# Selective-scan layer, latent attention and ternary feed-forward, with layer norms

A Trainium2 kernel in raw Bass, and a series of changes to it. Each change is traced through the code, then its result is given.

The opening phase runs a list of PE jobs, each into a pair of PSUM banks. A job waits on `act_free` or `dve_free` for the release of the job that held its pair before. After step 0, which is one product with `cb0`, comes a scan over seven steps of sixteen states. In it the Pool forms exponents in `dA`, ACT takes their `Exp` into four PSUM banks, the DVE updates `H`, ACT weighs each state into the four-slot ring `hc`, and the PE sums the states into bank 4. After the scan, PE, ACT, DVE and Pool run attention and the quantized feed-forward as software-pipelined slots of four head groups per step. Counting semaphores such as `h_s`, `hc_s` and `y_s` order every hand-over between engines, and also results passed between instructions of one engine.

## The inputs

The reference program's inputs, by name, type and shape:

~~~text
x: float32 [8, 128, 256]
ctx_512: float32 [8, 128, 64]
L0_attn_in_proj_w: float32 [1024, 256]
L0_attn_conv_w: float32 [512, 4]
L0_attn_x_proj_w: float32 [160, 512]
L0_attn_dt_proj_w: float32 [512, 128]
L0_attn_dt_proj_b: float32 [512]
L0_attn_A_log: float32 [512, 16]
L0_attn_D: float32 [512]
L0_attn_out_proj_w: float32 [256, 512]
L0_xattn_Wq: float32 [2048, 256]
L0_xattn_w_kc_q: float32 [16, 128, 192]
L0_xattn_w_kc_kv: float32 [16, 128, 64]
L0_xattn_W_qr: float32 [16, 192, 64]
L0_xattn_W_kr: float32 [16, 64, 64]
L0_xattn_Wo: float32 [256, 2048]
L0_ffn_w_up: float32 [512, 256]
L0_ffn_w_down: float32 [256, 512]
~~~

## The kernel

This version passes the check below. Parts that the changes do not touch are left out, as marked.

~~~python
from contextlib import ExitStack
import numpy as np
import concourse.bass as bass
from concourse import mybir
F32 = mybir.dt.float32
BF16 = mybir.dt.bfloat16
ALU = mybir.AluOpType
ACT = mybir.ActivationFunctionType
AX = mybir.AxisListType
P = 128
T = 8
DM = 256
DI = 512
NST = 16
CONV = 4
RANK = 128
NH = 16
DQ = 192
HQ = DQ // 2
DC = 64
FF = 512
TOK = T * P
KM = DM // P
CI = DI // P
SA = 2
AG = NST // SA
NA = 4
RING = 4
WRING = 4
MRING = 2 * (DM + DQ)
BEHIND = 3
PE_SIDE = (4, 8, 12, 15)
ACT_SIDE = (11, 15, NST + 2, NST + 6)
G = 4
HG = NH // G
QC = HG * HQ // P
LN_EPS = 1e-5
Q_EPS = 1e-5
QB = 127.0
ROUND = 1.5 * 2.0 ** 23
# ... lines 41 to 43 left out
def need(eng, sem, count):
    if isinstance(count, int) and count <= 0:
        return
    eng.wait_ge(sem, count)
def decoder_layer(nc, x_fm, x_tiles, wx, wz, conv_w, w_xp, w_dt, b_dt, a_log, d_skip, w_out,
                  w_q, w_kcq, w_qr, w_kr, w_kckv, w_o, ctx_kv, w_up, w_dn,
                  ident_c, rope_q, rope_kv, had, zeros, out, zs_dram, ud_dram, x1_dram, a_dram):
    with ExitStack() as stack:
        def sb(name, shape, dt=F32):
            return stack.enter_context(nc.sbuf_tensor(name, shape, dt))
        def sem(name):
            return stack.enter_context(nc.semaphore(name))
        ps = stack.enter_context(nc.psum_tensor("ps", [P, 8, 512], F32))
# ... lines 57 to 105 left out
        U = reg_b[:, 0:4096].rearrange("p (c n) -> p c n", c=CI)
        E = reg_b[:, 4096:6144].rearrange("p (s n) -> p s n", s=2)
# ... lines 108 to 124 left out
        H = reg_b[:, 0:NST * DI].rearrange("p (n d) -> p n d", n=NST)
# ... lines 126 to 209 left out
        for job in jobs:
            before[job] = held.get(slot_of[job])
            held[slot_of[job]] = job
        def pair(job):
            return ps[:, 2 * slot_of[job]:2 * slot_of[job] + 2, :]
        def flat(job):
            return pair(job).rearrange("p a n -> p (a n)")
        def side_bank(job):
            return ps[:, 5 + 2 * (side_pos[job] % 2), :]
        scores_of = ps[:, 3:6:2, 0:256].rearrange("p e (i n) -> p e i n", i=2)
        context_of = ps[:, 7, 256:512]
        block = stack.enter_context(nc.Block())
        @block.sync
        def _(sp):
            sp.dma_start(wx_s, wx).then_inc(ld["wx"], 16)
            sp.dma_start(xT[:, :, 0:512], x_fm[:, :, 0:512]).then_inc(ld["xT"], 16)
            sp.dma_start(a_c, a_log.rearrange("n d -> (n d)").rearrange("(p j) -> p j", p=P)).then_inc(ld["alog"], 16)
            sp.dma_start(xT[:, :, 512:TOK], x_fm[:, :, 512:TOK]).then_inc(ld["xT2"], 16)
            sp.dma_start(convw_s[:, :, :], conv_w).then_inc(ld["convw"], 16)
            sp.dma_start(wz_s, wz).then_inc(ld["wz"], 16)
            sp.dma_start(ident[:, :], ident_c).then_inc(ld["consts"], 16)
            sp.dma_start(dsk_s[:, :], d_skip).then_inc(ld["dsk"], 16)
            sp.dma_start(wxp_s, w_xp).then_inc(ld["xp"], 16)
            sp.dma_start(wdt_s, w_dt).then_inc(ld["xp"], 16)
            sp.dma_start(wup_raw, w_up).then_inc(ld["ffw"], 16)
            sp.dma_start(wdn_raw, w_dn).then_inc(ld["ffw"], 16)
            sp.wait_ge(ae_s, 1)
            sp.dma_start(a_dram.rearrange("n d -> (n d)").rearrange("(p j) -> p j", p=P), a_c).then_inc(a_out, 16)
# ... lines 238 to 248 left out
            def store_gates(p):
                sp.wait_ge(act_free, freed[("Z", p)][1])
                sp.dma_start(zs_dram[:, :, p * P:(p + 1) * P].rearrange("t d b -> d t b"),
                             zs_st[:, p % 2, :].rearrange("p (t b) -> p t b", t=T)).then_inc(z_out[p % 2], 16)
            def store_skip(p):
                sp.wait_ge(act_free, freed[("UD", p)][1])
                sp.dma_start(ud_dram[2 * p:2 * p + 2].rearrange("t b d -> b t d"),
                             ud_st[:, p % 2, :].rearrange("p (t d) -> p t d", t=2)).then_inc(ud_out[p % 2], 16)
# ... lines 257 to 271 left out
            store_gates(3)
            sp.wait_ge(pe_job, pos[("Z", CI - 1)] + 1)
            sp.dma_start(nw_flat, zeros).then_inc(ld["zero"], 16)
            load_m(0)
            load_m(1)
            for o in z_out:
                sp.wait_ge(o, 16 * (CI // 2))
            for o in ud_out:
                sp.wait_ge(o, 16 * (T // 4))
# ... lines 281 to 300 left out
                    sp.dma_start(wqr_s, w_qr).then_inc(ld["wqr"], 16)
                    sp.dma_start(wkr_s, w_kr).then_inc(ld["wqr"], 16)
                for m in range(2, NH // 2):
                    if side_pos[("M", 2 * m - 3)] // per_step == t - 1 and side_pos[("M", 2 * m - 3)] % per_step >= 2:
                        load_m(m)
            sp.wait_ge(arg_s, AG * (T - 1))
            sp.wait_ge(da_s, NST * (T - 1))
            sp.dma_start(reg_a[:, 0:1536], rope_q).then_inc(ld_rope, 16)
            sp.dma_start(had_s, had).then_inc(ld_had, 16)
            sp.dma_start(wdn_again, w_dn).then_inc(ld_wdn, 16)
            store_x1(T - 1)
            sp.wait_ge(x1_out, 16 * T)
            def stage_x1(t):
                need(sp, ln2, 4 * t - 3)
                if isinstance(t, int) and t == 0:
                    sp.wait_ge(xa_s, 1)
                sp.dma_start(x1r, x1_dram[t]).then_inc(st_x1, 16)
            def store(t):
                sp.wait_ge(x3_s, t + 1)
# ... lines 320 to 327 left out
        def _(pe):
            def mm(o, l, r, start=True, stop=True):
                return pe.matmul(o, l, r, start=start, stop=stop)
            waited = set()
            def once(s, n):
                if (s.name, n) not in waited:
                    waited.add((s.name, n))
                    pe.wait_ge(s, n)
            for j, job in enumerate(jobs):
                kind, c = job
                if before[job]:
                    who, n = freed[before[job]]
                    pe.wait_ge(act_free if who == "act" else dve_free, n)
                o = pair(job)
                of = flat(job)
                if kind == "X":
                    once(ld["xT"], 16)
                    once(ld["wx"], 16)
                    for half in range(2):
                        if half:
                            once(ld["xT2"], 16)
# ... lines 349 to 363 left out
                elif kind == "BCT":
                    pe.wait_ge(dve_free, freed[("BC", 0)][1])
                    once(ld["consts"], 16)
                    for i in range(2):
# ... lines 368 to 430 left out
            Y = ps[:, 4, :]
# ... lines 432 to 434 left out
            def skip_sum(t):
                need(pe, y2_s, t)
                pe.wait_ge(st_u, 16 * (t + 1))
                for c in range(CI):
                    last = turn_onto(Y[:, c * P:(c + 1) * P], ud_t[:, c * P:(c + 1) * P], c == 0, False)
                last.then_inc(udm, 1)
            def state_sum(slot, count, last_state):
                pe.wait_ge(hc_s, count)
                for c in range(CI):
                    last = turn_onto(Y[:, c * P:(c + 1) * P], hc[:, slot, c * P:(c + 1) * P], False, last_state)
                last.then_inc(y_s, 1)
            def out_proj(t):
                pe.wait_ge(y2_s, t + 1)
                need(pe, x1_s, t)
                need(pe, x1Te, t)
                for c in range(CI):
                    mm(ps[:, 6, 0:DM], yT[:, c, :], w_out_s[:, c, :], c == 0, c == CI - 1)
                pe.wait_ge(st_x, 16 * (t + 1))
                for k in range(KM):
                    last = turn_onto(ps[:, 6, k * P:(k + 1) * P], x_t[:, k * P:(k + 1) * P], False, True)
                last.then_inc(op_s, 1)
            def turn_x1(t):
                pe.wait_ge(x1_s, t + 1)
                for k in range(KM):
                    last = pe.transpose(ps[:, 6, DM + k * P:DM + (k + 1) * P], x1[:, k * P:(k + 1) * P], ident[:, :])
                last.then_inc(x1Tm, 1)
            skip_sum(0)
            state_sum(0, 1, True)
            pe.wait_ge(ld["wout"], 16)
            for t in range(1, T):
                skip_sum(t)
                for n in range(NST):
                    state_sum((n + 1) % WRING, NST * (t - 1) + n + 2, n == NST - 1)
                    if n in PE_SIDE:
                        side_job(per_step * (t - 1) + PE_SIDE.index(n))
                    if n == 3:
                        out_proj(t - 1)
                    elif n == 11:
                        turn_x1(t - 1)
            pe.wait_ge(side_e, len(side))
            def project(t, g):
                k = G * t + g
# ... lines 477 to 486 left out
            def to_latent(k, g):
                pe.wait_ge(radd, k + 1)
                need(pe, qev, k)
                Q = ps[:, 2, :]
# ... lines 491 to 494 left out
            def to_latent_halves(g):
                Q = ps[:, 2, :]
                for ab in range(2):
                    q = rq[:, g % 2, ab]
                    mm(Q[DC:P, 0:P], Nw[:, g, ab, 1, DC:P], q[:, 1, :], False, ab == 1)
                    last = mm(Q[0:DC, P:2 * P], Nw[:, g, ab, 2, 0:DC], q[:, 1, :], False, ab == 1)
                last.then_inc(qmm, 1)
            def scores(k, t, g):
                pe.wait_ge(qev, k + 1)
                need(pe, pexp, k)
                if g == 0:
                    pe.wait_ge(kts_s, t + 1)
                for i in range(2):
                    for e in range(2):
                        r = slice(e * DC, (e + 1) * DC)
                        last = mm(scores_of[:, e, i, :], qk[r, g % 2, i, :], kvT_step[r, :])
                last.then_inc(smm, 1)
            def turn_prob(k, g):
                pe.wait_ge(nrm, k + 1)
                need(pe, pte, k)
                for h in range(HG):
                    last = pe.transpose(ps[:, 4, h * P:(h + 1) * P], prob[:, g % 2, h, :], ident[:, :])
                last.then_inc(ptm, 1)
            def context(k, t, g):
                pe.wait_ge(pte, k + 1)
                need(pe, cte, k)
                if g == 0:
                    need(pe, ln2, 4 * t - 3)
                    pe.wait_ge(kvs_s, t + 1)
                for i in range(HG // 2):
                    for e in range(2):
                        last = mm(context_of[e * DC:(e + 1) * DC, i * P:(i + 1) * P], kv_step,
                                  probT[:, g % 2, 2 * i + e, :])
                last.then_inc(cxm, 1)
            tail = ps[:, 6, :]
            tail16 = tail.bitcast(BF16)
            def merge_heads(t):
                pe.wait_ge(cte, G * t + G)
                need(pe, ln2, 4 * t - 3)
                for i in range(NH // 2):
                    last = mm(ps[:, 7, 0:DM], ctxT[:, i, :], Pw[:, i, :], i == 0, i == NH // 2 - 1)
                last.then_inc(om, 1)
            def ffn(t, step):
                if step == 5:
                    pe.wait_ge(xh_s, t + 1)
                    need(pe, ln3, 4 * t - 3)
                    for k in range(KM):
                        last = pe.transpose(tail[:, k * P:(k + 1) * P], xh[:, k * P:(k + 1) * P], ident[:, :])
                    last.then_inc(t5m, 1)
                elif step == 6:
                    pe.wait_ge(t5e, t + 1)
                    for k in range(KM):
                        last = mm(tail[:, k * P:(k + 1) * P], x2T[:, k, :], had_s)
                    last.then_inc(t6m, 1)
                elif step == 7:
                    pe.wait_ge(q1_s, t + 1)
                    for k in range(KM):
                        last = pe.transpose(tail16[:, k * P:(k + 1) * P], qb16[:, k * P:(k + 1) * P],
                                            identb[:, :])
                    last.then_inc(t7m, 1)
                elif step == 8:
                    pe.wait_ge(t7e, t + 1)
                    for k in range(KM):
                        last = mm(tail, qT16[:, k, :], wupq[:, k, :], k == 0, k == KM - 1)
                    last.then_inc(t8m, 1)
                elif step == 9:
                    pe.wait_ge(lev2_s, t + 1)
                    for k in range(FF // P):
                        last = pe.transpose(tail[:, k * P:(k + 1) * P], hr[:, k * P:(k + 1) * P], ident[:, :])
                    last.then_inc(t9m, 1)
                elif step == 10:
                    pe.wait_ge(t9e, t + 1)
                    for k in range(FF // P):
                        last = mm(tail[:, k * P:(k + 1) * P], hT[:, k, :], had_s)
                    last.then_inc(t10m, 1)
                elif step == 11:
                    pe.wait_ge(q2_s, t + 1)
                    for k in range(FF // P):
                        last = pe.transpose(tail16[:, k * P:(k + 1) * P], qb16[:, k * P:(k + 1) * P],
                                            identb[:, :])
                    last.then_inc(t11m, 1)
                elif step == 12:
                    pe.wait_ge(t11e, t + 1)
                    for k in range(FF // P):
                        last = mm(tail[:, 0:DM], qT16[:, k, :], wdnq[:, k, :], k == 0, k == FF // P - 1)
                    last.then_inc(t12m, 1)
            def slots(t, proj, merge, ff, lag=True, scan_end=False):
                for g in range(G):
                    k = G * t + g
                    places = [{0: 7, 2: 8}, {0: 9, 2: 10}, {2: 11, 4: 12}, {0: 5, 2: 6}][g]
                    def ffn_at(place):
                        if place in places and (merge if g == 3 else ff):
                            ffn(t - 1 if g == 3 else t - 2, places[place])
                    if proj:
                        project(t, g)
                    if scan_end and g == 0:
                        out_proj(T - 1)
                    if scan_end and g == 1:
                        turn_x1(T - 1)
                    if merge and g == 2:
                        merge_heads(t - 1)
                    ffn_at(0)
                    latents = (lag or g >= 1) and (proj or g < 1)
                    weights = (lag or g >= 2) and (proj or g < 2)
                    if latents:
                        to_latent(k - 1, (g - 1) % G)
                    ffn_at(1)
                    if weights:
                        turn_prob(k - 2, (g - 2) % G)
                    ffn_at(2)
                    if latents:
                        to_latent_halves((g - 1) % G)
                    if weights:
                        context(k - 2, t if g >= 2 else t - 1, (g - 2) % G)
                    ffn_at(3)
                    if latents:
                        scores(k - 1, t if g >= 1 else t - 1, (g - 1) % G)
                    ffn_at(4)
            pe.wait_ge(cst, 3)
            slots(0, True, False, False, lag=False, scan_end=True)
            pe.wait_ge(ld_had, 16)
            slots(1, True, True, False)
            with pe.Fori(2, T) as t:
                slots(t, True, True, True)
            slots(T, False, True, True)
            slots(T + 1, False, False, True, lag=False)
        @block.scalar
        def _(act):
            def take(job):
                act.wait_ge(pe_job, pos[job] + 1)
            act.wait_ge(ld["alog"], 16)
            act.activation(a_c, a_c, ACT.Exp).then_inc(ae_s, 1)
            act.wait_ge(cst, 1)
            act.activation(spare, neghalf, ACT.Silu).then_inc(act_passed, 1)
            act.wait_ge(ld["convw"], 16)
            def last_tap(c):
                take(("X", c))
                act.activation(U[:, c, :], flat(("X", c)), ACT.Copy,
                               scale=convw_s[:, c, CONV - 1:CONV]).then_inc(tap3, 1)
            def gated(c):
                act.wait_ge(dve_free, freed[("X", c)][1])
                act.activation(U[:, c, :], U[:, c, :], ACT.Silu).then_inc(silu_s, 1)
            def gates(p):
# ... lines 638 to 649 left out
            take(("DTR", 0))
            act.activation(dtr, flat(("DTR", 0)), ACT.Copy).then_inc(act_free, 1)
            def step_pair(buf, p):
                return buf[:, 2 * p:2 * p + 2, :].rearrange("p t d -> p (t d)")
            def squares_of(p):
                e = E[:, p % 2, :]
                act.wait_ge(dve_free, freed[("DT", p)][1])
                need(act, delta_s, p - 1)
                act.activation(e, step_pair(delta_r, p), ACT.Abs).then_inc(abs_s, 1)
                act.wait_ge(abs_s, p + 1)
                act.activation(e, e, ACT.Exp, scale=-1.0).then_inc(exp_s, 1)
                act.wait_ge(exp_s, p + 1)
                for i in range(len(LOG1P)):
                    if p >= 1:
                        act.wait_ge(soft_s, 5 * (p - 1) + (5 if i == 0 else i + 1))
                    act.activation(squares[i], e, ACT.Square, bias=shift[:, i:i + 1]).then_inc(sqr_s, 1)
            def skips(p):
                take(("UD", p))
                if p >= 2:
                    act.wait_ge(ud_out[p % 2], 16)
                act.activation(ud_st[:, p % 2, :], flat(("UD", p)), ACT.Copy).then_inc(act_free, 1)
            def decay(t, n):
                act.wait_ge(arg_s, AG * (t - 1) + n // SA + 1)
                need(act, h_s, NST * (t - 1) + n + 1 - RING)
                if t == 1 and n == 0:
                    act.wait_ge(act_free, freed[("Z", CI - 1)][1])
                if t == 1 and n == 2:
                    act.wait_ge(dve_free, freed[("TU", T // 2 - 1)][1])
                act.activation(ps[:, n % RING, :], dA[:, n // SA % RING, n % SA, :], ACT.Exp,
                               scale=-1.0).then_inc(da_s, 1)
            def weigh(t, n):
                act.wait_ge(h_s, NST * (t - 1) + n + 1)
                need(act, y_s, NST * (t - 1) + n + 2 - WRING)
                s = NST + n
                act.activation(hc[:, (n + 1) % WRING, :], H[:, n, :], ACT.Copy,
                               scale=bc[:, t, s:s + 1]).then_inc(hc_s, 1)
            squares_of(0)
            skips(0)
            skips(1)
            squares_of(1)
            gates(0)
            gates(1)
            skips(2)
            skips(3)
# ... lines 694 to 697 left out
            act.wait_ge(cb_s, 2)
            act.wait_ge(dve_free, freed[("TU", 0)][1])
            act.activation(hc[:, 0, :], du_r[:, 0, :], ACT.Copy, scale=cb0).then_inc(hc_s, 1)
            def take_x1(t):
                act.wait_ge(x1Tm, t + 1)
                act.activation(x1T[:, :, bass.ts(t, P)],
                               ps[:, 6, DM:2 * DM].rearrange("p (k n) -> p k n", k=KM), ACT.Copy).then_inc(x1Te, 1)
            nv = Nw[:, :, :, :, :].rearrange("p g a c n -> p (g a) c n")
            lo, hi = slice(0, DC), slice(DC, P)
            pieces = {0: [((0, 96), 0, lo, lo), ((96, 128), 0, hi, hi)],
                      1: [((0, 64), 1, hi, lo), ((64, 128), 2, lo, hi)],
                      2: [((0, 32), 3, lo, lo), ((32, 64), 3, hi, hi), ((64, 128), 3, hi, hi)]}
            def take_side(j):
                job = side[j]
                kind, c = job
# ... lines 713 to 734 left out
            def scan_step(t, carried):
                for n in range(NST):
                    decay(t, n)
                    if n >= BEHIND:
                        weigh(t, n - BEHIND)
                    elif carried:
                        weigh(t - 1, NST + n - BEHIND)
                    if n in ACT_SIDE:
                        take_side(per_step * (t - 1) + ACT_SIDE.index(n))
                    if carried and NST + n in ACT_SIDE:
                        take_side(per_step * (t - 2) + ACT_SIDE.index(NST + n))
                take_x1(t - 1)
            for t in range(1, T):
                scan_step(t, t > 1)
            for n in range(BEHIND):
                weigh(T - 1, NST + n - BEHIND)
            for j in range(len(side) - sum(n >= NST for n in ACT_SIDE), len(side)):
                take_side(j)
            take_x1(T - 1)
            def take_q(k, g):
                act.wait_ge(qmm, k + 1)
                need(act, smm, k - 1)
                act.activation(qk[:, g % 2].rearrange("p i n -> p (i n)"), ps[:, 2, 0:256], ACT.Copy).then_inc(qev, 1)
            def soft(k, g):
                act.wait_ge(mx, k + 1)
                need(act, ptm, k - 1)
                for h in range(HG):
                    last = act.activation(prob[:, g % 2, h, :], scores_of[:, h % 2, h // 2, :], ACT.Exp,
                                          bias=negm[:, g % 2, h:h + 1], accum_out=sums[:, g % 2, h:h + 1])
                last.then_inc(pexp, 1)
            def take_prob(k, g):
                act.wait_ge(ptm, k + 1)
                need(act, cxm, k - 1)
                act.activation(probT[:, g % 2].rearrange("p h n -> p (h n)"), ps[:, 4, :], ACT.Copy).then_inc(pte, 1)
            def take_ctx(k, t, g):
                act.wait_ge(cxm, k + 1)
                if g == 0:
                    need(act, om, t)
                act.activation(ctxT[:, 2 * g:2 * g + 2, :].rearrange("p i n -> p (i n)"), context_of,
                               ACT.Copy).then_inc(cte, 1)
            tail = ps[:, 6, :]
            tail16 = tail.bitcast(BF16)
            def ffn(t, step):
                if step == 5:
                    act.wait_ge(t5m, t + 1)
                    act.activation(x2T.rearrange("p k n -> p (k n)"), tail[:, 0:256], ACT.Copy).then_inc(t5e, 1)
                elif step == 9:
                    act.wait_ge(t9m, t + 1)
                    act.activation(hT.rearrange("p k n -> p (k n)"), tail, ACT.Copy).then_inc(t9e, 1)
                elif step == 7:
                    act.wait_ge(t7m, t + 1)
                    act.activation(qT16[:, 0:KM, :].rearrange("p k n -> p (k n)"), tail16[:, 0:256],
                                   ACT.Copy).then_inc(t7e, 1)
                elif step == 8:
                    act.wait_ge(t8m, t + 1)
                    act.wait_ge(deq_s, 2 * t + 1)
                    act.activation(hr, tail, ACT.Relu, scale=deq).then_inc(relu_s, 1)
                    act.wait_ge(relu_s, t + 1)
                    act.activation(hr, hr, ACT.Square).then_inc(sq_s, 1)
                elif step == 11:
                    act.wait_ge(t11m, t + 1)
                    act.activation(qT16.rearrange("p k n -> p (k n)"), tail16[:, 0:512], ACT.Copy).then_inc(t11e, 1)
            def slots(t, proj, merge, ff, lag=True):
                for g in range(G):
                    k = G * t + g
                    if ff and g == 1:
                        ffn(t - 2, 9)
                    if ff and g == 0:
                        ffn(t - 2, 7)
                    if merge and g == 3:
                        ffn(t - 1, 5)
                    if (lag or g >= 2) and (proj or g < 2):
                        take_prob(k - 2, (g - 2) % G)
                    if (lag or g >= 1) and (proj or g < 1):
                        take_q(k - 1, (g - 1) % G)
                    if ff and g == 0:
                        ffn(t - 2, 8)
                    if ff and g == 2:
                        ffn(t - 2, 11)
                    if (lag or g >= 2) and (proj or g < 2):
                        take_ctx(k - 2, t if g >= 2 else t - 1, (g - 2) % G)
                    if (lag or g >= 1) and (proj or g < 1):
                        soft(k - 1, (g - 1) % G)
            slots(0, True, False, False, lag=False)
            slots(1, True, True, False)
            with act.Fori(2, T) as t:
                slots(t, True, True, True)
            slots(T, False, True, True)
            slots(T + 1, False, False, True, lag=False)
        @block.gpsimd
        def _(pool):
            for i, (a, _) in enumerate(LOG1P):
                pool.memset(shift[:, i:i + 1], -a)
            pool.memset(neghalf, -0.5).then_inc(cst, 1)
            pool.memset(ones[:, :], 1.0).then_inc(cst, 1)
            pool.wait_ge(ld["consts"], 16)
            pool.tensor_copy(identb[:, :], ident[:, :]).then_inc(cst, 1)
            pool.wait_ge(ld["dsk"], 16)
            for c in range(CI):
                pool.tensor_scalar(diag_d[:, c, :], ident[:, :], dsk_s[:, c:c + 1], None, ALU.mult).then_inc(diagd_s, 1)
            pool.wait_ge(ld["ctx"], 32)
            hd = DC // 2
# ... lines 837 to 849 left out
                if isinstance(t, int) and t == 1:
                    pool.wait_ge(ld[f"abc{g * SA // NA}"], 16)
                need(pool, da_s, NST * (t - 1) + SA * (g + 1 - RING))
                pool.sem_inc(pool_passed, 1)
                pool.tensor_tensor(dA[:, g % RING], delta_r[:, bass.ds(t, 1), :].to_broadcast([P, SA, DI]),
                                   Abc[:, g * SA:(g + 1) * SA, :], ALU.mult).then_inc(arg_s, 1)
            def rstd_of(v, r, s, n, o):
                pool.wait_ge(s, n)
                pool.tensor_tensor(r, v, neghalf, ALU.pow).then_inc(o, 1)
            pool.wait_ge(delta_s, T // 2)
            for o in ud_out:
                pool.wait_ge(o, 16 * (T // 4))
            def scan_step(t):
                for g in range(AG):
                    arg(t, g)
                rstd_of(veps, rstd, ln1, 3 * t, rs1)
            scan_step(1)
            with pool.Fori(2, T) as t:
                scan_step(t)
            rstd_of(veps, rstd, ln1, 3 * T, rs1)
            def rope_sum(k, g):
                pool.wait_ge(ropem, k + 1)
                need(pool, qmm, k - 1)
                pool.tensor_tensor(rq[:, g % 2].rearrange("p a c n -> p (a c n)"),
# ... lines 874 to 884 left out
            def step_kT(t):
# ... lines 886 to 889 left out
                pool.tensor_copy(kvT_step, kvT[:, bass.ds(t, 1), :].rearrange("p t n -> p (t n)")).then_inc(kts_s, 1)
            def slots(t, proj, merge, ff):
                for g in range(G):
                    if proj and g == 1:
                        step_kT(t)
                    if proj and g == 2:
                        step_kv(t)
                    if merge and g == 3:
                        keep_x2(t - 1)
                    if proj:
                        rope_sum(G * t + g, g)
                    if merge and g == 2:
                        rstd_of(veps2, rstd2, ln2, 4 * t, rs2)
                    if ff and g == 2:
                        rstd_of(veps2, rstd2, ln3, 4 * t - 4, rs3)
# ... lines 905 to 911 left out
        def _(dve):
            def take(job):
                dve.wait_ge(pe_job, pos[job] + 1)
# ... lines 915 to 934 left out
            dve.tensor_scalar(wsc, flat(("FF", 0))[:, 0:2], 1.0 / (FF * DM), Q_EPS, ALU.mult,
                              ALU.max).then_inc(dve_free, 1)
            dve.wait_ge(dve_free, freed[("FF", 0)][1])
            dve.reciprocal(rws, wsc).then_inc(ffs, 1)
            dve.wait_ge(ffs, 3)
            def ternary(i, raw, dst):
                n = 3 + 2 * i
                dve.tensor_scalar(raw, raw, rws[:, i:i + 1], -1.0, ALU.mult, ALU.max).then_inc(ffs, 1)
                dve.wait_ge(ffs, n + 1)
                dve.tensor_scalar(raw, raw, 1.0, ROUND, ALU.min, ALU.add).then_inc(ffs, 1)
                dve.wait_ge(ffs, n + 2)
                dve.tensor_scalar(dst.rearrange("p k n -> p (k n)"), raw, -ROUND, None, ALU.add).then_inc(ffq, 1)
            def biased(p):
                take(("DT", p))
                dve.tensor_tensor(delta_r[:, 2 * p:2 * p + 2, :], pair(("DT", p)),
                                  bdt_bc.to_broadcast([P, 2, DI]), ALU.add).then_inc(dve_free, 1)
            def step_pair(buf, p):
                return buf[:, 2 * p:2 * p + 2, :].rearrange("p t d -> p (t d)")
            def softplus(p):
                acc = squares[0]
                e = E[:, p % 2, :]
                for i, (_, b) in enumerate(LOG1P):
                    dve.wait_ge(sqr_s, len(LOG1P) * p + i + 1)
                    if i == 0:
                        dve.tensor_scalar(acc, acc, b * b, LOG1P_LEAD, ALU.add, ALU.mult).then_inc(soft_s, 1)
                    else:
                        dve.scalar_tensor_tensor(acc, squares[i], b * b, acc, ALU.add, ALU.mult).then_inc(soft_s, 1)
                    dve.wait_ge(soft_s, 5 * p + i + 1)
                dve.tensor_tensor(e, e, acc, ALU.mult).then_inc(soft_s, 1)
                dve.wait_ge(soft_s, 5 * p + 5)
                delta = step_pair(delta_r, p)
                dve.scalar_tensor_tensor(delta, delta, 0.0, e, ALU.max, ALU.add).then_inc(delta_s, 1)
            def step_inputs(p):
                take(("TU", p))
                dve.wait_ge(delta_s, p + 1)
                dve.tensor_tensor(step_pair(du_r, p), flat(("TU", p)), step_pair(delta_r, p), ALU.mult
                                  ).then_inc(dve_free, 1)
            dve.wait_ge(ld["bdt"], 16)
            ternary(0, wup_raw, wupq[:, :, :])
            biased(0)
            biased(1)
            biased(2)
            take(("BC", 0))
            dve.tensor_copy(bcT, flat(("BC", 0))[:, 0:2 * P]).then_inc(dve_free, 1)
            biased(3)
            take(("BCT", 0))
            dve.tensor_copy(bc[:, :, :].rearrange("p (j i) n -> p i j n", i=2),
                            flat(("BCT", 0))[:, 0:2 * P].rearrange("p (i j n) -> p i j n", i=2, n=2 * NST)
                            ).then_inc(dve_free, 1)
            softplus(0)
            dve.wait_ge(dve_free, freed[("BCT", 0)][1])
            dve.tensor_tensor(cb_n[:, :], bc[:, 0, 0:NST], bc[:, 0, NST:2 * NST], ALU.mult).then_inc(cb_s, 1)
            softplus(1)
            dve.wait_ge(cb_s, 1)
            dve.tensor_reduce(cb0, cb_n[:, :], AX.X, ALU.add).then_inc(cb_s, 1)
            step_inputs(0)
            softplus(2)
            step_inputs(1)
            softplus(3)
            step_inputs(2)
            step_inputs(3)
            dve.wait_ge(dve_free, freed[("TU", T // 2 - 1)][1])
            def step_du(t):
                return du_r[:, bass.ds(t, 1), :].rearrange("p t d -> p (t d)")
            def step_b(t, n):
                return bc[:, bass.ds(t, 1), n:n + 1].rearrange("p t n -> p (t n)")
            def state_decay(t, n):
                dve.wait_ge(da_s, NST * (t - 1) + n + 1)
                E_n = ps[:, n % RING, :]
                if isinstance(t, int) and t == 1:
                    dve.scalar_tensor_tensor(E_n, E_n, step_b(0, n), step_du(0), ALU.mult,
                                             ALU.mult).then_inc(dah_s, 1)
                    return
                dve.tensor_tensor(E_n, E_n, H[:, n, :], ALU.mult).then_inc(dah_s, 1)
            def state_add(t, n):
                dve.wait_ge(dah_s, NST * (t - 1) + n + 1)
                if not (isinstance(t, int) and t == 1):
                    dve.wait_ge(hc_s, NST * (t - 2) + n + 2)
                dve.scalar_tensor_tensor(H[:, n, :], step_du(t), step_b(t, n), ps[:, n % RING, :], ALU.mult,
                                         ALU.add).then_inc(h_s, 1)
            def gate(t):
                dve.wait_ge(y_s, NST * t + 1)
                dve.wait_ge(st_z, 16 * (t + 1))
                need(dve, op_s, t)
                dve.tensor_tensor(yT[:, :, :].rearrange("p c n -> p (c n)"), ps[:, 4, :], zs_t[:, :],
                                  ALU.mult).then_inc(y2_s, 1)
            def center(chain, start, xin, st, ag, ve):
# ... lines 1022 to 1030 left out
            def norm1(t):
                dve.wait_ge(rs1, t + 1)
                need(dve, x1_out, 16 * t)
                need(dve, x1Tm, t)
                dve.tensor_scalar(x1[:, :], ps[:, 6, 0:DM], aggr[:, 0:1], rstd, ALU.subtract,
                                  ALU.mult).then_inc(x1_s, 1)
            def scan_step(t):
                state_decay(t, 0)
                for n in range(NST):
                    if n < NST - 1:
                        state_decay(t, n + 1)
                    state_add(t, n)
                    if n == 3:
                        gate(t - 1)
                    elif n == 9:
                        norm1_stats(t - 1)
                    elif n == 11:
                        norm1(t - 1)
# ... lines 1049 to 1057 left out
            def row_max(k, g):
                dve.wait_ge(smm, k + 1)
                need(dve, pexp, k - 1)
                dve.tensor_reduce(negm[:, g % 2].rearrange("p (i e) -> p e i", e=2), scores_of, AX.X,
                                  ALU.max, negate=True).then_inc(mx, 1)
            def normalize(k, g):
                dve.wait_ge(pexp, k + 1)
                dve.reciprocal(rsum, sums[:, g % 2]).then_inc(rcp, 1)
                dve.wait_ge(rcp, k + 1)
                dve.tensor_tensor(prob[:, g % 2], prob[:, g % 2], rsum.unsqueeze(2).to_broadcast([P, HG, P]),
                                  ALU.mult).then_inc(nrm, 1)
            tail = ps[:, 6, :]
            def norm2(t):
                dve.wait_ge(st_x1, 16 * (t + 1))
                dve.wait_ge(om, t + 1)
                need(dve, x3_s, t - 1)
                dve.tensor_tensor(xpre2, ps[:, 7, 0:DM], x1r, ALU.add).then_inc(ln2, 1)
                dve.wait_ge(ln2, 4 * t + 1)
                center(ln2, 4 * t + 1, xpre2, stats2, aggr2, veps2)
                dve.wait_ge(rs2, t + 1)
                need(dve, xr_s, t)
                dve.tensor_scalar(x2_new, xpre2, aggr2[:, 0:1], rstd2, ALU.subtract, ALU.mult).then_inc(x2_s, 1)
                dve.wait_ge(x2_s, t + 1)
                need(dve, t5m, t)
                dve.tensor_tensor(xh[:, 0:P], x2_new[:, 0:P], x2_new[:, P:DM], ALU.add)
                dve.tensor_tensor(xh[:, P:DM], x2_new[:, 0:P], x2_new[:, P:DM], ALU.subtract).then_inc(xh_s, 1)
            def quantize(t, n, src, m, inv, de, w, chain, done):
# ... lines 1085 to 1096 left out
                dve.tensor_scalar(qb16[:, 0:n], qf[:, 0:n], -ROUND, None, ALU.add).then_inc(done, 1)
            def ffn(t, step, normed=None):
                if step == 9:
                    dve.wait_ge(sq_s, t + 1)
                    rows = hr.rearrange("p (a b n) -> p a b n", a=2, b=2)
                    mid = qf.rearrange("p (a b n) -> p a b n", a=2, b=2)
                    dve.tensor_tensor(mid[:, 0], rows[:, 0], rows[:, 1], ALU.add)
                    dve.tensor_tensor(mid[:, 1], rows[:, 0], rows[:, 1], ALU.subtract).then_inc(lev_s, 1)
                    dve.wait_ge(lev_s, t + 1)
                    dve.tensor_tensor(rows[:, :, 0], mid[:, :, 0], mid[:, :, 1], ALU.add)
                    dve.tensor_tensor(rows[:, :, 1], mid[:, :, 0], mid[:, :, 1], ALU.subtract).then_inc(lev2_s, 1)
                elif step == 6:
                    dve.wait_ge(t6m, t + 1)
                    quantize(t, DM, tail[:, 0:DM], qmax, qinv, deq, wsc[:, 0:1], q1c, q1_s)
                elif step == 10:
                    dve.wait_ge(t10m, t + 1)
                    quantize(t, FF, tail, qmax2, qinv2, deq2, wsc[:, 1:2], q2c, q2_s)
                else:
                    dve.wait_ge(t12m, t + 1)
                    dve.wait_ge(deq_s, 2 * t + 2)
                    dve.wait_ge(xr_s, t + 1)
                    dve.wait_ge(x2_s, normed)
                    dve.scalar_tensor_tensor(xpre2, tail[:, 0:DM], deq2, x2, ALU.mult, ALU.add).then_inc(ln3, 1)
            def norm3(t):
                dve.wait_ge(ln3, 4 * t + 1)
                center(ln3, 4 * t + 1, xpre2, stats2, aggr2, veps2)
                dve.wait_ge(rs3, t + 1)
                need(dve, out_s, 16 * t)
                dve.tensor_scalar(x3, xpre2, aggr2[:, 0:1], rstd2, ALU.subtract, ALU.mult).then_inc(x3_s, 1)
            def slots(t, proj, merge, ff, lag=True, scan_end=False):
                for g in range(G):
                    k = G * t + g
                    if (lag or g >= 2) and (proj or g < 2):
                        normalize(k - 2, (g - 2) % G)
                    if proj:
                        rope(k, g)
                    if scan_end and g == 0:
                        norm1_stats(T - 1)
                        norm1(T - 1)
                    if merge and g == 2:
                        norm2(t - 1)
                    if merge and g == 3:
                        ffn(t - 1, 6)
                    if ff and g == 1:
                        ffn(t - 2, 10)
                    if (lag or g >= 1) and (proj or g < 1):
                        row_max(k - 1, (g - 1) % G)
                    if ff and g == 0:
                        ffn(t - 2, 9)
                    if ff and g == 2:
                        ffn(t - 2, 12, t if merge else T)
                        norm3(t - 2)
            gate(T - 1)
            dve.wait_ge(ld_rope, 16)
            slots(0, True, False, False, lag=False, scan_end=True)
            dve.wait_ge(ld_wdn, 16)
            ternary(1, wdn_again, wdnq[:, :, :])
            slots(1, True, True, False)
            with dve.Fori(2, T) as t:
                slots(t, True, True, True)
            slots(T, False, True, True)
            slots(T + 1, False, False, True, lag=False)
def _rope_tables(length, dim):
    inv = (np.float32(1.0) / np.power(np.float32(10000.0), np.arange(0, dim, 2, dtype=np.float32)
                                      / np.float32(dim))).astype(np.float32)
    f = np.arange(length, dtype=np.float32)[:, None] * inv[None, :]
    return (np.repeat(np.sin(f), 2, axis=-1).astype(np.float32),
            np.repeat(np.cos(f), 2, axis=-1).astype(np.float32))
def _hadamard(n):
    h = np.ones((1, 1), np.float32)
    while h.shape[0] < n:
# ... lines 1168 to 1187 left out
def kernel(**inputs):
# ... lines 1189 to 1219 left out
    args = [nc.dram_tensor(n, v.shape, F32, kind="ExternalInput").ap() for n, v in arrays.items()]
    args.append(nc.dram_tensor("out", (T, P, DM), F32, kind="ExternalOutput").ap())
    args += [nc.dram_tensor(n, (T, P, w), F32, kind="Internal").ap()
             for n, w in (("zs_dram", DI), ("ud_dram", DI), ("x1_dram", DM))]
    args.append(nc.dram_tensor("a_dram", (NST, DI), F32, kind="Internal").ap())
# ... lines 1225 to 1228 left out
~~~

## The check

Each version is built for the chip and then run in the instruction-level simulator with its race detector on. The run must end, and the outputs must be finite and agree with the reference within bounds. A version can fail by a data race (a PSUM bank conflict among them), a semaphore race, a deadlock, NaN or inf, wrong values, a read of memory that it has not written, or a refusal by the build. The simulator fills memory that was never written with NaN and refuses most reads of bytes that still belong to an earlier tile.

## Change 1, to the kernel above

~~~diff
--- before.py
+++ after.py
@@ -981,12 +981,14 @@
             dve.tensor_copy(bc[:, :, :].rearrange("p (j i) n -> p i j n", i=2),
                             flat(("BCT", 0))[:, 0:2 * P].rearrange("p (i j n) -> p i j n", i=2, n=2 * NST)
                             ).then_inc(dve_free, 1)
+            biased(3)
             softplus(0)
             dve.wait_ge(dve_free, freed[("BCT", 0)][1])
             dve.tensor_tensor(cb_n[:, :], bc[:, 0, 0:NST], bc[:, 0, NST:2 * NST], ALU.mult).then_inc(cb_s, 1)
-            softplus(1)
+            ternary(1, wdn_raw, wdnq[:, :, :])
             dve.wait_ge(cb_s, 1)
             dve.tensor_reduce(cb0, cb_n[:, :], AX.X, ALU.add).then_inc(cb_s, 1)
+            softplus(1)
             step_inputs(0)
             softplus(2)
             step_inputs(1)
@@ -1149,8 +1151,6 @@
             gate(T - 1)
             dve.wait_ge(ld_rope, 16)
             slots(0, True, False, False, lag=False, scan_end=True)
-            dve.wait_ge(ld_wdn, 16)
-            ternary(1, wdn_again, wdnq[:, :, :])
             slots(1, True, True, False)
             with dve.Fori(2, T) as t:
                 slots(t, True, True, True)
~~~

The change issues `biased(3)` after the `bc` copy, runs `ternary(1, wdn_raw, ...)` before `softplus(1)`, and removes the later `ld_wdn` wait and `ternary(1, wdn_again, ...)`. Two things are to be checked: whether `wdn_raw` and `wdnq` share no live bytes with other data at the new place, and whether the increments of `dve_free` occur in the number and order that `freed` records.

`wdn_raw` and `wdnq` are placed in lines that are not printed. The new `ternary(1, wdn_raw, wdnq[:, :, :])` comes after the added `biased(3)` on the DVE queue, so that call is reached first.

The kernel already calls `biased(3)` between the copy into `bcT` and `take(("BCT", 0))`, and the diff leaves that call in. Let F be `dve_free` after job FF. DT 0 to 2 give F+1 to F+3, BC F+4, the first `biased(3)` F+5, BCT F+6 and the second `biased(3)` F+7.

Both calls write `delta_r[:, 6:8, :]`. The second waits only through `take(("DT", 3))`, a `pe_job` count that the first call already had. The copy between them waits on `pe_job` too, and the printed wait of the PE's BCT job is for BC's release, F+4, one short of the first call's F+5. No wait on `dve_free` separates the two writes, and the Vector engine page says that the drain between instructions is no visibility fence. The two writes are unordered.

The extra release is a second fault: F+7 belongs to TU 0, and F+5 already gives away the pair that is read again. The write conflict exists as soon as the second call issues, whatever the other engines do.

Verdict: it fails with a data race.

Result: the version failed with a data race.

~~~text
RaceCondition: Single-core race (core 0)
WRITE(reg_c) without proper synchronization with prior op WRITE(reg_c) which is DVE instruction #24, but this WRITE is only synchronized with DVE instructions through #23.
Prior Instruction I-3259 : DVE TensorTensor wait:S[pe_job]>=11 out=[dt.float32@reg_c_set+3072:[[8192, 128], [1, 1024]]] in=[dt.float32@ps_set+3072:[[4096, 128], [1, 1024]], dt.float32@mring_set:[[1792, 128], [0, 2], [1, 512]]] op=AluOpType.add  update:S[dve_free]++1
Current Instruction I-3263 : DVE TensorTensor wait:S[pe_job]>=11 out=[dt.float32@reg_c_set+3072:[[8192, 128], [1, 1024]]] in=[dt.float32@ps_set+3072:[[4096, 128], [1, 1024]], dt.float32@mring_set:[[1792, 128], [0, 2], [1, 512]]] op=AluOpType.add  update:S[dve_free]++1
~~~

## Change 2, to the kernel above

~~~diff
--- before.py
+++ after.py
@@ -216,7 +216,7 @@
             return pair(job).rearrange("p a n -> p (a n)")
         def side_bank(job):
             return ps[:, 5 + 2 * (side_pos[job] % 2), :]
-        scores_of = ps[:, 3:6:2, 0:256].rearrange("p e (i n) -> p e i n", i=2)
+        scores_of = ps[:, 3:5, 0:256].rearrange("p e (i n) -> p e i n", i=2)
         context_of = ps[:, 7, 256:512]
         block = stack.enter_context(nc.Block())
         @block.sync
@@ -513,7 +513,7 @@
                 pe.wait_ge(nrm, k + 1)
                 need(pe, pte, k)
                 for h in range(HG):
-                    last = pe.transpose(ps[:, 4, h * P:(h + 1) * P], prob[:, g % 2, h, :], ident[:, :])
+                    last = pe.transpose(ps[:, 5, h * P:(h + 1) * P], prob[:, g % 2, h, :], ident[:, :])
                 last.then_inc(ptm, 1)
             def context(k, t, g):
                 pe.wait_ge(pte, k + 1)
@@ -616,8 +616,23 @@
             slots(1, True, True, False)
             with pe.Fori(2, T) as t:
                 slots(t, True, True, True)
-            slots(T, False, True, True)
-            slots(T + 1, False, False, True, lag=False)
+            last = G * T - 1
+            to_latent(last, G - 1)
+            to_latent_halves(G - 1)
+            ffn(T - 2, 7)
+            turn_prob(last - 1, G - 2)
+            scores(last, T - 1, G - 1)
+            ffn(T - 2, 8)
+            context(last - 1, T - 1, G - 2)
+            turn_prob(last, G - 1)
+            ffn(T - 2, 9)
+            context(last, T - 1, G - 1)
+            ffn(T - 2, 10)
+            merge_heads(T - 1)
+            ffn(T - 2, 11)
+            ffn(T - 2, 12)
+            for step in range(5, 13):
+                ffn(T - 1, step)
         @block.scalar
         def _(act):
             def take(job):
@@ -765,7 +780,7 @@
             def take_prob(k, g):
                 act.wait_ge(ptm, k + 1)
                 need(act, cxm, k - 1)
-                act.activation(probT[:, g % 2].rearrange("p h n -> p (h n)"), ps[:, 4, :], ACT.Copy).then_inc(pte, 1)
+                act.activation(probT[:, g % 2].rearrange("p h n -> p (h n)"), ps[:, 5, :], ACT.Copy).then_inc(pte, 1)
             def take_ctx(k, t, g):
                 act.wait_ge(cxm, k + 1)
                 if g == 0:
@@ -819,8 +834,19 @@
             slots(1, True, True, False)
             with act.Fori(2, T) as t:
                 slots(t, True, True, True)
-            slots(T, False, True, True)
-            slots(T + 1, False, False, True, lag=False)
+            last = G * T - 1
+            take_q(last, G - 1)
+            ffn(T - 2, 7)
+            take_prob(last - 1, G - 2)
+            soft(last, G - 1)
+            ffn(T - 2, 8)
+            take_ctx(last - 1, T - 1, G - 2)
+            take_prob(last, G - 1)
+            ffn(T - 2, 9)
+            take_ctx(last, T - 1, G - 1)
+            ffn(T - 2, 11)
+            for step in (5, 7, 8, 9, 11):
+                ffn(T - 1, step)
         @block.gpsimd
         def _(pool):
             for i, (a, _) in enumerate(LOG1P):
@@ -970,23 +996,24 @@
                 dve.tensor_tensor(step_pair(du_r, p), flat(("TU", p)), step_pair(delta_r, p), ALU.mult
                                   ).then_inc(dve_free, 1)
             dve.wait_ge(ld["bdt"], 16)
-            ternary(0, wup_raw, wupq[:, :, :])
             biased(0)
             biased(1)
-            biased(2)
             take(("BC", 0))
             dve.tensor_copy(bcT, flat(("BC", 0))[:, 0:2 * P]).then_inc(dve_free, 1)
-            biased(3)
+            ternary(0, wup_raw, wupq[:, :, :])
+            biased(2)
             take(("BCT", 0))
             dve.tensor_copy(bc[:, :, :].rearrange("p (j i) n -> p i j n", i=2),
                             flat(("BCT", 0))[:, 0:2 * P].rearrange("p (i j n) -> p i j n", i=2, n=2 * NST)
                             ).then_inc(dve_free, 1)
+            biased(3)
             softplus(0)
             dve.wait_ge(dve_free, freed[("BCT", 0)][1])
             dve.tensor_tensor(cb_n[:, :], bc[:, 0, 0:NST], bc[:, 0, NST:2 * NST], ALU.mult).then_inc(cb_s, 1)
-            softplus(1)
+            ternary(1, wdn_raw, wdnq[:, :, :])
             dve.wait_ge(cb_s, 1)
             dve.tensor_reduce(cb0, cb_n[:, :], AX.X, ALU.add).then_inc(cb_s, 1)
+            softplus(1)
             step_inputs(0)
             softplus(2)
             step_inputs(1)
@@ -1123,7 +1150,7 @@
                 dve.wait_ge(rs3, t + 1)
                 need(dve, out_s, 16 * t)
                 dve.tensor_scalar(x3, xpre2, aggr2[:, 0:1], rstd2, ALU.subtract, ALU.mult).then_inc(x3_s, 1)
-            def slots(t, proj, merge, ff, lag=True, scan_end=False):
+            def slots(t, proj, merge, ff, lag=True, scan_end=False, maximum_first=False):
                 for g in range(G):
                     k = G * t + g
                     if (lag or g >= 2) and (proj or g < 2):
@@ -1135,11 +1162,14 @@
                         norm1(T - 1)
                     if merge and g == 2:
                         norm2(t - 1)
+                    early = maximum_first and g == 3
+                    if early:
+                        row_max(k - 1, g - 1)
                     if merge and g == 3:
                         ffn(t - 1, 6)
                     if ff and g == 1:
                         ffn(t - 2, 10)
-                    if (lag or g >= 1) and (proj or g < 1):
+                    if (lag or g >= 1) and (proj or g < 1) and not early:
                         row_max(k - 1, (g - 1) % G)
                     if ff and g == 0:
                         ffn(t - 2, 9)
@@ -1152,10 +1182,23 @@
             dve.wait_ge(ld_wdn, 16)
             ternary(1, wdn_again, wdnq[:, :, :])
             slots(1, True, True, False)
-            with dve.Fori(2, T) as t:
+            with dve.Fori(2, T - 1) as t:
                 slots(t, True, True, True)
-            slots(T, False, True, True)
-            slots(T + 1, False, False, True, lag=False)
+            slots(T - 1, True, True, True, maximum_first=True)
+            last = G * T - 1
+            normalize(last - 1, G - 2)
+            row_max(last, G - 1)
+            normalize(last, G - 1)
+            ffn(T - 2, 9)
+            ffn(T - 2, 10)
+            norm2(T - 1)
+            ffn(T - 2, 12, T)
+            norm3(T - 2)
+            ffn(T - 1, 6)
+            ffn(T - 1, 9)
+            ffn(T - 1, 10)
+            ffn(T - 1, 12, T)
+            norm3(T - 1)
 def _rope_tables(length, dim):
     inv = (np.float32(1.0) / np.power(np.float32(10000.0), np.arange(0, dim, 2, dtype=np.float32)
                                       / np.float32(dim))).astype(np.float32)
~~~

The change moves scores and probability transposes to other PSUM banks, writes the last slots out flat, reorders the DVE's `biased` and `ternary(0, ...)` calls, and adds `ternary(1, wdn_raw, ...)`. Two things are to be checked: whether `dve_free` reaches each count in `freed` only after the job named there, and whether every `ffs` wait inside each `ternary` call is met only by the instruction before it.

Let F be `dve_free` after job FF. In the kernel DT 0, 1, 2 release at F+1 to F+3, BC at F+4, `biased(3)` at F+5 and BCT at F+6. `freed` is unchanged and follows that order: the wait for `freed[("BCT", 0)][1]` after `softplus(0)` has exactly F+6 to meet.

The new order is DT 0, DT 1, BC, DT 2, BCT, DT 3. F+5 now comes with the copy of BCT, and `biased(3)` raises F+6. The PE job that `before` puts behind `("DT", 3)` waits for F+5, so it may start writing that bank pair while `biased(3)` still has `pair(("DT", 3))` to read. No other printed line orders this write after this read. The PSUM page says that the hardware does not arbitrate two engines in one bank and quadrant.

`ternary(0, ...)` waits for `ffs` 4 and 5, and `ternary(1, ...)` for 6 and 7. The kept call on `wdn_again` starts with `ffs` at 7, so both its waits pass before its own instructions give 8 and 9. That second fault lies behind the whole scan, so the bank conflict is met first.

Verdict: it fails with a data race.

Result: the version failed with a data race.

~~~text
PsumBankConflict: PSUM bank conflict (core 0): PE WRITE(ps) and the earlier DVE READ(ps) both use PSUM bank 6, partitions 0-31, and nothing orders them: the earlier instruction is DVE instruction #25 and engine PE is only synchronized with DVE instructions through #24. Two engines may not access one 2048-byte PSUM bank within the same 32-partition quadrant at the same time, reads included and whether or not their bytes overlap (here partitions 0-127 on DVE and 0-127 on PE): the bank is one single-ported RAM per partition and the hardware does not arbitrate. On trn2 the NEFF runs to completion and NRT reports TRAINIUM_NC_ERROR_TYPE_PSUM_COLLISION (NRT_EXEC_COMPLETED_WITH_ERR, code 1004), a colliding read can return corrupted data and a colliding Activation or DVE write is mostly dropped; measured for every pairing of a PE write, an Activation read or write and a DVE read or write in one block, clean across quadrants and across banks. Order the two with a semaphore wait, or put them on different banks. (neuron-cc's scheduler fences such pairs, in a pass concourse does not run; Tile serializes the accesses to each PSUM bank.)
[cut]
~~~

## Change 3, to the kernel above

~~~diff
--- before.py
+++ after.py
@@ -443,6 +443,13 @@
                 for c in range(CI):
                     last = turn_onto(Y[:, c * P:(c + 1) * P], hc[:, slot, c * P:(c + 1) * P], False, last_state)
                 last.then_inc(y_s, 1)
+            def state_product(t, n, slot, count, last_state):
+                pe.wait_ge(hc_s, count)
+                pe.wait_ge(h_s, NST * (t - 1) + n + 1)
+                for c in range(CI):
+                    last = pe.matmul(Y[:, c * P:(c + 1) * P], H[:, n, c * P:(c + 1) * P], hc[:, slot, 0:P],
+                                     start=False, stop=last_state, skip_group_check=True)
+                last.then_inc(y_s, 1)
             def out_proj(t):
                 pe.wait_ge(y2_s, t + 1)
                 need(pe, x1_s, t)
@@ -464,7 +471,10 @@
             for t in range(1, T):
                 skip_sum(t)
                 for n in range(NST):
-                    state_sum((n + 1) % WRING, NST * (t - 1) + n + 2, n == NST - 1)
+                    if n % 2:
+                        state_product(t, n, (n + 1) % WRING, NST * (t - 1) + n + 2, n == NST - 1)
+                    else:
+                        state_sum((n + 1) % WRING, NST * (t - 1) + n + 2, n == NST - 1)
                     if n in PE_SIDE:
                         side_job(per_step * (t - 1) + PE_SIDE.index(n))
                     if n == 3:
@@ -678,9 +688,13 @@
                 act.activation(ps[:, n % RING, :], dA[:, n // SA % RING, n % SA, :], ACT.Exp,
                                scale=-1.0).then_inc(da_s, 1)
             def weigh(t, n):
-                act.wait_ge(h_s, NST * (t - 1) + n + 1)
                 need(act, y_s, NST * (t - 1) + n + 2 - WRING)
                 s = NST + n
+                if n % 2:
+                    act.activation(hc[:, (n + 1) % WRING, 0:P], ident[:, :], ACT.Copy,
+                                   scale=bc[:, t, s:s + 1]).then_inc(hc_s, 1)
+                    return
+                act.wait_ge(h_s, NST * (t - 1) + n + 1)
                 act.activation(hc[:, (n + 1) % WRING, :], H[:, n, :], ACT.Copy,
                                scale=bc[:, t, s:s + 1]).then_inc(hc_s, 1)
             squares_of(0)
@@ -1009,7 +1023,7 @@
             def state_add(t, n):
                 dve.wait_ge(dah_s, NST * (t - 1) + n + 1)
                 if not (isinstance(t, int) and t == 1):
-                    dve.wait_ge(hc_s, NST * (t - 2) + n + 2)
+                    dve.wait_ge(y_s if n % 2 else hc_s, NST * (t - 2) + n + 2)
                 dve.scalar_tensor_tensor(H[:, n, :], step_du(t), step_b(t, n), ps[:, n % RING, :], ALU.mult,
                                          ALU.add).then_inc(h_s, 1)
             def gate(t):
~~~

The change has the PE form odd states' terms as a product of `H[:, n, :]` with a scaled identity in `hc`, in place of transposing a scaled copy. Two things are to be checked: whether `state_product` puts the same values at the same places of `Y` as `state_sum`, and whether the `y_s` count in `state_add` is reached only after the PE has read the old `H[:, n, :]`.

For odd n, `weigh` writes `ident` times `bc[:, t, s:s + 1]` into `hc[:, (n + 1) % WRING, 0:P]`. The TensorE page gives a matmul as lhsT.T @ rhs. With `H` stationary and this diagonal moving, row d, column p of `Y` gains H[p, d] times token p's scalar, which is the transpose of the scaled copy. The four slices and `start=False` are unchanged. `h_s` at 16(t-1)+n+1 orders the PE behind `state_add(t, n)`, and `hc_s` behind `weigh`. `ident` has landed: `decay` waits on `arg_s`, which the Pool raises behind `pool.wait_ge(ld["consts"], 16)`.

`state_sum(0, 1, True)` makes `y_s` 1, so state n of step t-1 makes it 16(t-2)+n+2. That is the count `state_add(t, n)` waits for at odd n, and it sits on the last of four matmuls, which complete in order. The DVE's own read of `H` is closed by `dah_s`.

States 1 and 3 come before `gate(t - 1)`, yet the PE's terms for them come behind `skip_sum(t - 1)`, whose `y2_s` count `gate(t - 2)` gave a step earlier, and behind `h_s` and `hc_s` counts of step t-1. The waits form no circle.

Verdict: it passes the check.

Result: the version passed the check.
